# A change to a kernel

A Trainium2 kernel in raw Bass. Each change is traced through the code before it is run; then its result is given, and at the end why.

## The inputs

From the reference program:

~~~python
kernel_name = 'mk_adaln_d1_jaxref_r2_370ba4'
~~~

The reference program's inputs, by name, type and shape:

~~~text
L0_attn_x: float32 [8, 2048, 512]
L0_attn_time_decay: float32 [512]
L0_attn_time_first: float32 [512]
L0_attn_Wk: float32 [512, 512]
L0_attn_Wv: float32 [512, 512]
L0_attn_Wr: float32 [512, 512]
L0_attn_Wo: float32 [512, 512]
L0_attn_ln_gamma: float32 [512]
L0_attn_ln_beta: float32 [512]
L0_ffn_router_w0: float32 [512, 32]
L0_ffn_wg0: float32 [32, 512, 256]
L0_ffn_wu0: float32 [32, 512, 256]
L0_ffn_wd0: float32 [32, 256, 512]
L0_ffn_router_w1: float32 [512, 32]
L0_ffn_wg1: float32 [32, 512, 256]
L0_ffn_wu1: float32 [32, 512, 256]
L0_ffn_wd1: float32 [32, 256, 512]
L0_c: float32 [8, 512]
L0_wmod: float32 [512, 3072]
~~~

## The kernel

This version passes the check below. Parts that the changes do not touch are left out, as marked.

~~~python
from contextlib import ExitStack
import concourse.bass as bass
import concourse.mybir as mybir
P = 128
F32 = mybir.dt.float32
F32R = mybir.dt.float32r
BF16 = mybir.dt.bfloat16
U32 = mybir.dt.uint32
ALU = mybir.AluOpType
ACT = mybir.ActivationFunctionType
AX_X = mybir.AxisListType.X
EPS = 1e-5
TT = 512
TJ = TT // P
BANK = 512
NBANK = 8
CA1, SA, CB1, SB, GA, GBH = range(6)
PROJ = ((0, 1, 2), (8, 9, 10), (11, 12, 13), (18, 20, 21))
OUTP, RANK, BACKT, LOGIT, FRONTT = 3, 7, 14, 19, 22
GROUPS = 26
def wait(eng, sem, value):
    if isinstance(value, int) and value <= 0:
        return
    eng.wait_ge(sem, value)
# ... lines 25 to 28 left out
    for sem, value in waits:
# ... lines 30 to 55 left out
        return (b * SPLITS + done) * 32
    return b * (SPLITS * 32) + done * 32
PARTS = ((0, 2048), (1024, 3072), (4096, 5120))
def build(nc, x, vec, wkvr, wo, rw, wex, cT, wmod, out):
    B, T, C = x.shape
    N = B * T
    KC = C // P
    STEPS = N // TT
    SPB = T // TT
    G, E = 2, rw.shape[1] // 2
    GE = G * E
    H = 256
    WROW = KC * 2 * H + (H // P) * C
    ROWS = GE * N // P
    TILES = 2 * N // P + E
    SLOTS = G * TILES
    COLS = -(-SLOTS // P)
    assert SPB == 4 and KC == 4 and C == BANK and TILES % 8 == 0 and N % P == 0 and E == B * 4
    assert GROUPS * SPB % NBANK == 0 and SPLITS == 3 * 4 and WROW == 3 * 1024
    xf = x.rearrange("b t c -> (b t) c")
    mod_d = nc.dram_tensor("mod_d", (B, 6 * C), F32, kind="Internal").ap()
    h2g_d = nc.dram_tensor("h2g_d", (N + P, 2 * C), F32, kind="Internal").ap()
    list_d = nc.dram_tensor("list_d", ((ROWS + 1) * P, 2), F32, kind="Internal").ap()
    wsp_d = nc.dram_tensor("wsp_d", (GE * P, 2 * WROW), F32, kind="Internal").ap()
    with ExitStack() as whole:
        ident = whole.enter_context(nc.sbuf_tensor("ident", [P, P], F32))
        ps = whole.enter_context(nc.psum_tensor("ps", [P, NBANK, BANK], F32))
        base = whole.enter_context(nc.sbuf_tensor("base", [P, GE], F32))
        first_entry = whole.enter_context(nc.sbuf_tensor("first_entry", [P, GE], F32))
        with nc.cleanup_on_exit():
            stage_a(nc, locals())
        stage_c(nc, locals())
def stage_a(nc, L):
    B, KC, GE, E, G, C = L["B"], L["KC"], L["GE"], L["E"], L["G"], L["C"]
    N, wex, out = L["N"], L["wex"], L["out"]
    ps, ident, base, first_entry = L["ps"], L["ident"], L["base"], L["first_entry"]
    xf, mod_d, h2g_d, list_d, wsp_d = L["xf"], L["mod_d"], L["h2g_d"], L["list_d"], L["wsp_d"]
    ROWS = L["ROWS"]
    R = TJ * G
    with ExitStack() as ctx:
        def sb(name, shape, dt=F32):
            return ctx.enter_context(nc.sbuf_tensor(name, shape, dt))
        def sem(name):
            return nc.alloc_semaphore(name)
        xin = sb("xin", [P, 4, TJ, C])
        hb = sb("hb", [P, TJ, C])
# ... lines 102 to 104 left out
        wTh = sb("wTh", [P, 3, KC, C], F32R)
        wTl = sb("wTl", [P, 3, KC, C], F32R)
        woh = sb("woh", [P, KC, C], F32R)
        wol = sb("wol", [P, KC, C], F32R)
# ... lines 109 to 119 left out
        h2 = sb("h2", [P, TJ, C])
        sraw = sb("sraw", [P, 2, 1024])
        shigh = sb("shigh", [P, 1024], F32R)
        sidx = sb("sidx", [P, 2, R * 2], U32)
# ... lines 124 to 127 left out
        i8 = sb("i8", [P, R, 8], U32)
# ... lines 129 to 137 left out
        mod = sb("mod", [P, 5, C])
        iota = sb("iota", [P, E])
# ... lines 140 to 147 left out
        half = sb("half", [P, TJ])
# ... lines 149 to 156 left out
        listed, zeroed = sem("listed"), sem("zeroed")
# ... lines 158 to 192 left out
        def bank(s, q):
            return ps[:, (s * GROUPS + q) % NBANK, :]
# ... lines 195 to 199 left out
        def bank_free(pe, b, s, q):
            at = s * GROUPS + q - NBANK
            while isinstance(b, int) and at > -GROUPS and not worked(4 * b + at // GROUPS, at % GROUPS):
                at -= NBANK
            s0, q0 = at // GROUPS, at % GROUPS
            if q0 == LOGIT:
                who, m, v, s0 = lg_copied, 1, 1, s0 - 1
            elif BACKT <= q0 < BACKT + KC:
                who, m, v, s0 = h2T_copied, 4, q0 - BACKT + 1, s0 - 1
            elif q0 >= FRONTT:
                who, m, v, s0 = x_split, 4, q0 - FRONTT + 1, s0 + 1
            elif q0 == RANK:
                who, m, v, s0 = base_moved, 1, 1, s0 - 2
            elif OUTP <= q0 < RANK:
# ... lines 214 to 220 left out
        def _(sp):
# ... lines 222 to 231 left out
            def store_h2(b, s):
                wait(sp, h2_ready, cnt(b, s, 4, 4))
                row = b * (4 * TT) + s * TT
                sp.dma_start(h2g_d[bass.ds(row, TT), 0:C].rearrange("(j p) c -> p j c", p=P), h2[:]
                             ).then_inc(h2_out, 16)
            def spread_gate(b):
                sp.dma_start(h2g_d[bass.ds(b * (4 * TT), 4 * TT), C:2 * C],
                             mod_d[bass.ds(b, 1), GBH * C:(GBH + 1) * C].to_broadcast([4 * TT, C])
                             ).then_inc(gb_out, 16)
            def load_mod(b, first, n, sem_):
                sp.dma_start(mod[:, first:first + n, :].rearrange("p r c -> p (r c)"),
                             mod_d[bass.ds(b, 1), first * C:(first + n) * C].to_broadcast([P, n * C])
# ... lines 244 to 285 left out
                if s == 0 and not first:
                    wait(sp, h2_ready, cnt(b, -1, 4, 4))
                    load_mod(b, CB1, 2, modb_in)
                for j in jobs[2:]:
                    stored(j)
                    loaded(j)
                if s == 3:
                    spread_gate(b)
            load_x(0, 0)
            load_mod(0, CA1, 2, modf_in)
            load_x(0, 1)
            load_mod(0, CB1, 2, modb_in)
            load_mod(0, GA, 1, ga_in)
            stage_in(0, 0)
            stage_in(0, 1)
            rows = list_d[0:ROWS * P, :].rearrange("(p a n) c -> p a (n c)", p=P, n=8 * P)
            pattern = h2T[:].rearrange("p k t -> p (k t)")
            sp.dma_start(rows, pattern.unsqueeze(1).to_broadcast([P, ROWS // (8 * P), 8 * P * 2])).then_inc(listed, 16)
            sp.dma_start(list_d[ROWS * P:(ROWS + 1) * P, :].rearrange("n c -> (n c)").unsqueeze(0),
                         pattern[0:1, 0:2 * P]).then_inc(listed, 16)
            zero = hit[:].rearrange("p k r e -> p (k r e)")
            for half in range(2):
                sp.dma_start(h2g_d[N:N + P, half * C:(half + 1) * C], zero).then_inc(zeroed, 16)
            sp.dma_start(out[N:N + P, :], zero).then_inc(zeroed, 16)
            for s in range(4):
                step(0, s, True)
            with sp.Fori(1, B) as b:
                for s in range(4):
                    step(b, s, False)
            store_x1(B, -1)
            store_h2(B, -1)
            stage_out(B - 1, JOBS - 1)
            sp.wait_ge(x1_out, 16 * 4 * B)
            sp.wait_ge(h2_out, 16 * 4 * B)
            sp.wait_ge(gb_out, 16 * B)
            sp.wait_ge(stg_out, 32 * SPLITS * B)
            for par in range(2):
                sp.wait_ge(x_in[par], 16 * (B + 1))
                sp.wait_ge(x_in[2 + par], 16 * B)
            sp.wait_ge(modf_in, 16 * (B + 1))
            sp.wait_ge(ga_in, 16 * (B + 1))
            sp.wait_ge(stg_in[0], 16 * (JOBS // 2 * B + 1))
            sp.wait_ge(stg_in[1], 16 * (JOBS // 2 * B))
        @block.tensor
        def _(pe):
            def split3(o, lh, ll, rh, rl, first, last):
                nc.tensor.matmul(o, lh, rh, start=first, stop=False)
                nc.tensor.matmul(o, lh, rl, start=False, stop=False)
                return nc.tensor.matmul(o, ll, rh, start=False, stop=last)
            def project(b, s, dc, parts=(0, 1, 2)):
                d = slice(dc * P, (dc + 1) * P)
                for w in parts:
                    q = PROJ[dc][w]
                    bank_free(pe, b, s, q)
                    for k in range(KC):
                        if dc == 0 and w == 0:
                            pe.wait_ge(x_split, cnt(b, s, 4, k + 1))
                        last = split3(bank(s, q), wTh[:, w, k, d], wTl[:, w, k, d],
                                      xTh[:, k, :], xTl[:, k, :], k == 0, k == KC - 1)
                    last.then_inc(proj_done, 1)
            def back(b, s):
                pe.wait_ge(h2_ready, cnt(b, s - 1, 4, 4))
                for k in range(KC):
                    bank_free(pe, b, s, BACKT + k)
                    for j in range(TJ):
                        last = nc.tensor.transpose(bank(s, BACKT + k)[:, j * P:(j + 1) * P],
                                                   h2[:, j, k * P:(k + 1) * P], ident[:])
                    last.then_inc(backT_done, 1)
            def logits(b, s):
                bank_free(pe, b, s, LOGIT)
                pe.wait_ge(h2T_copied, cnt(b, s - 1, 4, 4))
                for j in range(TJ):
                    for k in range(KC):
                        last = nc.tensor.matmul(bank(s, LOGIT)[:, j * GE:(j + 1) * GE],
                                                h2T[:, k, j * P:(j + 1) * P], rws[:, k, :],
                                                start=(k == 0), stop=(k == KC - 1))
                last.then_inc(logit_done, 1)
            def front(b, s):
                pe.wait_ge(z_ready, cnt(b, s + 1, 4, 4))
                for k in range(KC):
                    bank_free(pe, b, s, FRONTT + k)
                    for j in range(TJ):
                        last = nc.tensor.transpose(bank(s, FRONTT + k)[:, j * P:(j + 1) * P],
                                                   hb[:, j, k * P:(k + 1) * P], ident[:])
                    last.then_inc(frontT_done, 1)
            def output(b, s):
# ... lines 372 to 374 left out
                for j in range(TJ):
                    t = slice(j * P, (j + 1) * P)
                    bank_free(pe, b, s, OUTP + j)
                    for k in range(KC):
                        last = split3(bank(s, OUTP + j), sTh[:, k, t], sTl[:, k, t],
                                      woh[:, k, :], wol[:, k, :], k == 0, k == KC - 1)
                    last.then_inc(out_done, 1)
            def ranks(b, s):
# ... lines 383 to 389 left out
                for j in range(TJ):
                    last = nc.tensor.matmul(o[:, TJ * GE:(TJ + 1) * GE], oneb[:], hits[:, j, :],
                                            start=(j == 0), stop=(j == TJ - 1))
                last.then_inc(rank_done, 1)
# ... lines 394 to 515 left out
        def _(pool):
            def rstd(var_sem, var, per_done, rs, done, b, s):
                pool.wait_ge(var_sem, cnt(b, s, 1, 1))
                wait(pool, per_done, cnt(b, s - 1, 4, 4))
                nc.gpsimd.tensor_tensor(rs[:], var[:], half[:], ALU.pow).then_inc(done, 1)
            def receive(b, s, dc):
                pool.wait_ge(wkv_ready, cnt(b, s, 4, dc + 1))
                pool.wait_ge(r_sig, cnt(b, s, 4, dc + 1))
                nc.gpsimd.tensor_tensor(sg[:, dc % 2, :], sg[:, dc % 2, :], aa[:, dc % 2, :], ALU.mult
                                        ).then_inc(s_ready, 1)
            def scale_wo(b, j):
# ... lines 527 to 529 left out
                half = sraw[:, j].rearrange("p (k d) -> p k d", k=2)
                nc.gpsimd.tensor_tensor(half, half, mod[:, GA:GA + 1, :].to_broadcast([P, 2, C]),
                                        ALU.mult).then_inc(wo_scaled, 1)
# ... lines 533 to 544 left out
            def scatter(b, s, first, last):
# ... lines 546 to 549 left out
                for i in range(first, last):
                    nc.gpsimd.indirect_dma_start(
                        out=list_d, out_offset=bass.IndirectOffsetOnAxis(ap=sidx[:, s % 2, i:i + 1], axis=0),
                        in_=pairs[:, s % 2, i, :], in_offset=None).then_inc(scattered[s % 2], 16)
# ... lines 554 to 600 left out
        def _(dve):
            V = nc.vector
            def norm_front(b, s, part):
                u = s % 4
                if part == 0:
# ... lines 606 to 615 left out
                    V.tensor_scalar(vaf[:], mvf[:, :, 1], EPS, None, ALU.add).then_inc(f_var, 1)
                elif part == 1:
# ... lines 618 to 621 left out
                    for j in range(TJ):
                        V.scalar_tensor_tensor(out=hb[:, j, :], in0=xin[:, u, j, :], scalar=mvf[:, j, 0:1],
                                               in1=mod[:, CA1, :], op0=ALU.subtract, op1=ALU.mult).then_inc(h_half, 1)
                elif part == 2:
                    dve.wait_ge(f_rstd, cnt(b, s, 1, 1))
                    for j in range(TJ):
                        dve.wait_ge(h_half, cnt(b, s, 4, j + 1))
                        V.scalar_tensor_tensor(out=hb[:, j, :], in0=hb[:, j, :], scalar=rsf[:, j:j + 1],
                                               in1=mod[:, SA, :], op0=ALU.mult, op1=ALU.add).then_inc(h_ready, 1)
# ... lines 631 to 640 left out
                    V.tensor_scalar(vag[:], mvg[:, :, 1], EPS, None, ALU.add).then_inc(g_var, 1)
                else:
                    dve.wait_ge(g_rstd, cnt(b, s, 1, 1))
                    wait(dve, z_ready, cnt(b, s - 1, 4, 4))
                    V.scalar_tensor_tensor(out=nmg[:], in0=mvg[:, :, 0], scalar=-1.0, in1=rsg[:],
                                           op0=ALU.mult, op1=ALU.mult).then_inc(g_nm, 1)
# ... lines 647 to 651 left out
            def chunk(b, s, dc):
# ... lines 653 to 656 left out
                V.scalar_tensor_tensor(out=kv[:], in0=bank(s, PROJ[dc][1]), scalar=bias[:, 1, dc:dc + 1],
                                       in1=kb[:], op0=ALU.add, op1=ALU.mult).then_inc(kv_ready, 1)
# ... lines 659 to 666 left out
                V.scalar_tensor_tensor(out=wk[:], in0=kv[:], scalar=gs[:, dc, s:s + 1],
                                       in1=pw[:, dc, :], op0=ALU.mult, op1=ALU.mult).then_inc(wk_ready, 1)
                dve.wait_ge(wk_ready, cnt(b, s, 4, dc + 1))
                dve.wait_ge(carry, cnt(b, s, 4, dc + 1))
                V.tensor_tensor_scan(cs[:, 1:TT + 1], ones[:, 0:1].to_broadcast([P, TT]), wk[:],
                                     cs[:, 0:1], ALU.mult, ALU.add).then_inc(scan, 1)
# ... lines 673 to 675 left out
                V.scalar_tensor_tensor(out=aa[:, u, :], in0=kv[:], scalar=tfc[:, dc:dc + 1],
                                       in1=cs[:, 0:TT], op0=ALU.mult, op1=ALU.add).then_inc(wkv_ready, 1)
            def residual(b, s):
                u = s % 4
                for j in range(TJ):
                    dve.wait_ge(out_done, cnt(b, s, 4, j + 1))
                    V.tensor_tensor(xin[:, u, j, :], bank(s + 1, OUTP + j), xin[:, u, j, :],
                                    ALU.add).then_inc(x1_ready, 1)
# ... lines 684 to 692 left out
                V.tensor_scalar(vab[:], mvb[:, :, 1], EPS, None, ALU.add).then_inc(b_var, 1)
            def modulate(b, s):
# ... lines 695 to 698 left out
                for j in range(TJ):
                    V.scalar_tensor_tensor(out=h2[:, j, :], in0=xin[:, s % 4, j, :], scalar=mvb[:, j, 0:1],
                                           in1=mod[:, CB1, :], op0=ALU.subtract, op1=ALU.mult).then_inc(h2_half, 1)
                dve.wait_ge(b_rstd, cnt(b, s, 1, 1))
                for j in range(TJ):
                    dve.wait_ge(h2_half, cnt(b, s, 4, j + 1))
                    V.scalar_tensor_tensor(out=h2[:, j, :], in0=h2[:, j, :], scalar=rsb[:, j:j + 1],
                                           in1=mod[:, SB, :], op0=ALU.mult, op1=ALU.add).then_inc(h2_ready, 1)
            def topk(b, s):
                for r in range(R):
                    if r == 0:
                        gate(dve, (lg_copied, cnt(b, s, 1, 1)),
                             (top_idx, cnt(b, s - 1, 8, 8)), (top_kept, cnt(b, s - 1, 2, 2)))
                    V.max(m8[:, r, :], lgt[:, r, :]).then_inc(top_max, 1)
                for r in range(R):
                    gate(dve, (top_max, cnt(b, s, 8, r + 1)), (idx_f, cnt(b, s - 1, 1, 1)))
                    V.max_index(i8[:, r, :], m8[:, r, :], lgt[:, r, :]).then_inc(top_idx, 1)
                wait(dve, exped, cnt(b, s - 1, 9, 9))
                V.tensor_scalar(nm[:], m8[:, :, 0], -1.0, None, ALU.mult).then_inc(top_kept, 1)
                V.tensor_tensor(d2[:], m8[:, :, 1], m8[:, :, 0], ALU.subtract).then_inc(top_kept, 1)
                dve.wait_ge(top_idx, cnt(b, s, 8, 8))
                wait(dve, hit_ready, cnt(b, s - 1, 1, 1))
                V.tensor_copy(ixf[:], i8[:, :, 0:2]).then_inc(idx_f, 1)
                dve.wait_ge(idx_f, cnt(b, s, 1, 1))
                wait(dve, at_sum, cnt(b, s - 1, 1, 1))
                if isinstance(b, int) and b == 0 and s == 0:
                    dve.wait_ge(zeroed, 48)
                V.tensor_tensor(hit[:], iota[:].unsqueeze(1).unsqueeze(1).to_broadcast([P, 2, R, E]),
                                ixf[:].rearrange("p r k -> p k r").unsqueeze(3).to_broadcast([P, 2, R, E]),
                                ALU.is_equal).then_inc(hit_ready, 1)
                dve.wait_ge(hit_ready, cnt(b, s, 1, 1))
                wait(dve, rank_done, cnt(b, s - 1, 1, 1))
                V.tensor_tensor(hits[:].rearrange("p j e -> p (j e)"), hit[:, 0].rearrange("p r e -> p (r e)"),
                                hit[:, 1].rearrange("p r e -> p (r e)"), ALU.add).then_inc(hits_ready, 1)
            def place(b, s):
                u = s % 2
                o = bank(s + 2, RANK)
                dve.wait_ge(rank_done, cnt(b, s, 1, 1))
                wait(dve, base_moved, cnt(b, s - 1, 1, 1))
                wait(dve, at_hit, cnt(b, s - 1, 1, 1))
                V.tensor_tensor(qq[:], o[:, 0:TJ * GE].rearrange("p (j e) -> p j e", j=TJ),
                                base[:].unsqueeze(1).to_broadcast([P, TJ, GE]), ALU.add).then_inc(rank_read, 1)
                dve.wait_ge(rank_read, cnt(b, s, 1, 1))
                V.tensor_tensor(base[:], o[:, TJ * GE:(TJ + 1) * GE], base[:], ALU.add).then_inc(base_moved, 1)
                dve.wait_ge(base_moved, cnt(b, s, 1, 1))
                V.tensor_tensor(hit[:].rearrange("p k r e -> p k (r e)"), hit[:].rearrange("p k r e -> p k (r e)"),
                                qq[:].rearrange("p j e -> p (j e)").unsqueeze(1).to_broadcast([P, 2, R * E]),
                                ALU.mult).then_inc(at_hit, 1)
                dve.wait_ge(at_hit, cnt(b, s, 1, 1))
                wait(dve, slot_ready, cnt(b, s - 1, 1, 1))
                V.tensor_reduce(slf[:], hit[:], AX_X, ALU.add).then_inc(at_sum, 1)
# ... lines 750 to 754 left out
                V.tensor_tensor(wv[:, :, 1], e2[:], wv[:, :, 0], ALU.mult).then_inc(w_ready, 1)
                V.tensor_scalar(pairs[:, u, :, 0], pairs[:, u, :, 0], 2.0 * TT, None, ALU.add).then_inc(id_ready, 1)
# ... lines 757 to 791 left out
def setup(nc, L, A):
    B, KC, C, E, GE = L["B"], L["KC"], L["C"], L["E"], L["GE"]
    ps, ident = L["ps"], L["ident"]
    names = ("xin", "hb", "wTh", "wTl", "pw", "gs", "kb", "kv", "wk", "h2", "rws", "iota", "ones", "tri",
             "oneb", "bias", "tdc", "tfc", "gmc", "btc", "half", "hit", "h2T", "pairs", "mod", "aa", "sg")
    (xin, hb, wTh, wTl, pw, gs, kb, kv, wk, h2, rws, iota, ones, tri,
     oneb, bias, tdc, tfc, gmc, btc, half, hit, h2T, pairs, mod, aa, sg) = (A[n] for n in names)
# ... lines 799 to 806 left out
    with ExitStack() as ctx:
        def sem(name):
            return nc.alloc_semaphore(name)
# ... lines 810 to 819 left out
        def _(sp):
# ... lines 821 to 825 left out
            for i in range(6):
                if i >= 3:
                    sp.wait_ge(modded, i - 2)
                sp.dma_start(wm[i % 3], L["wmod"][:, i * C:(i + 1) * C].rearrange("(k p) d -> p k d", p=P)
                             ).then_inc(wm_in[i % 3], 16)
            sp.dma_start(rws[:], L["rw"].rearrange("(k p) e -> p k e", p=P)).then_inc(rw_in, 16)
            for i, r in enumerate(ORDER):
                sp.wait_ge(row_done, i + 1)
                sp.dma_start(L["mod_d"][:, r * C:(r + 1) * C], mrow[i]).then_inc(mod_out, 16)
# ... lines 835 to 837 left out
        def _(pool):
            g = nc.gpsimd
            g.memset(ident[:], 0.0).then_inc(filled, 1)
# ... lines 841 to 843 left out
            g.memset(half[:], -0.5)
# ... lines 845 to 847 left out
            g.iota(pattern[:, :, :, 0], [[0, 8], [1, P]], base=L["N"], channel_multiplier=0,
                   allow_small_or_imprecise_dtypes=True)
            ids = pairs[:].rearrange("p u (j k) c -> p u j k c", j=TJ)[:, :, :, :, 0]
            for u in range(2):
                g.iota(ids[:, u], [[P, TJ], [0, 4]], base=(u - 2) * TT, channel_multiplier=1,
                       allow_small_or_imprecise_dtypes=True)
            for t in (L["base"], L["first_entry"]):
                g.iota(t[:], [[L["N"], GE]], base=0, channel_multiplier=0, allow_small_or_imprecise_dtypes=True)
            g.iota(iota[:], [[1, E]], base=0, channel_multiplier=0, allow_small_or_imprecise_dtypes=True)
            pool.wait_ge(filled, 2)
            g.affine_select(out=ident[:], in_=ident[:], compare_op=ALU.not_equal, fill=1.0, base=0,
                            pattern=[[-1, P]], channel_multiplier=1)
            g.affine_select(out=tri[:], in_=tri[:], compare_op=ALU.is_gt, fill=0.0, base=0,
                            pattern=[[1, P]], channel_multiplier=-1)
# ... lines 862 to 871 left out
        def _(pe):
            for w in range(3):
# ... lines 874 to 876 left out
                for dc in range(KC):
                    for k in range(KC):
                        at = w * KC + dc
                        last = nc.tensor.matmul(ps[:, 6, at:at + 1], raw[w][:, k, dc * P:(dc + 1) * P],
                                                btc[:, k:k + 1], start=(k == 0), stop=(k == KC - 1))
                last.then_inc(biased, 1)
            pe.wait_ge(silu, 1)
            for i in range(6):
                pe.wait_ge(wm_in[i % 3], 16 * (i // 3 + 1))
                for k in range(KC):
                    last = nc.tensor.matmul(ps[0:B, i, :], csil[:, k, :], wm[i % 3][:, k, :],
                                            start=(k == 0), stop=(k == KC - 1))
                last.then_inc(modded, 1)
        @block.vector
        def _(dve):
            V = nc.vector
            n = [0]
            def link(ins):
                n[0] += 1
                ins.then_inc(chain, 1)
                dve.wait_ge(chain, n[0])
            dve.wait_ge(sig, 3)
            V.tensor_tensor(csil, cin, csig, ALU.mult).then_inc(silu, 1)
            for w in range(3):
                dve.wait_ge(raw_in[w], 16)
                dve.wait_ge(biased, w + 1)
                for k in range(KC):
                    V.tensor_scalar(raw[w][:, k, :], raw[w][:, k, :], gmc[:, k:k + 1], None,
                                    ALU.mult).then_inc(scaled, 1)
            V.tensor_copy(bias[:].rearrange("p w k -> p (w k)"), ps[:, 6, 0:3 * KC])
# ... lines 907 to 911 left out
            link(V.tensor_copy(tdn, tdc[:]))
            m = 1
            while m < TT:
                V.tensor_tensor(pw[:, :, m:2 * m], pw[:, :, 0:m], tdn.unsqueeze(2).to_broadcast([P, KC, m]),
                                ALU.mult).then_inc(chain, 1)
                n[0] += 1
                dve.wait_ge(chain, n[0])
                link(V.tensor_tensor(tdn, tdn, tdn, ALU.mult))
                m *= 2
            for i in range(3):
                link(V.tensor_tensor(gs[:, :, i + 1:i + 2], gs[:, :, i:i + 1], tdn.unsqueeze(2), ALU.mult))
            for i, r in enumerate(ORDER):
                dve.wait_ge(modded, i + 1)
                p = ps[0:B, i, :]
                if r in (SA, SB):
                    V.tensor_copy(mrow[i], p).then_inc(row_done, 1)
                elif r in (CA1, CB1):
                    V.tensor_scalar(mrow[i], p, 1.0, None, ALU.add).then_inc(row_done, 1)
                else:
                    sign, size = kv[0:B, :], wk[0:B, :]
                    link(V.tensor_scalar(size, p, -1.0, None, ALU.mult))
                    link(V.tensor_tensor(size, size, p, ALU.max))
                    link(V.tensor_scalar(size, size, 0.25, 0.5 if r == GBH else 1.0, ALU.max, ALU.mult))
                    link(V.tensor_scalar(sign, p, 0.0, 2.0, ALU.is_ge, ALU.mult))
                    V.scalar_tensor_tensor(out=mrow[i], in0=sign, scalar=-1.0, in1=size, op0=ALU.add,
                                           op1=ALU.mult).then_inc(row_done, 1)
                    dve.wait_ge(row_done, i + 1)
def stage_c(nc, L):
    KC, C, H, N, E, GE, G, B = L["KC"], L["C"], L["H"], L["N"], L["E"], L["GE"], L["G"], L["B"]
    ROWS, TILES, SLOTS, COLS = L["ROWS"], L["TILES"], L["SLOTS"], L["COLS"]
    ps, ident, base, first_entry = L["ps"], L["ident"], L["base"], L["first_entry"]
    h2g_d, list_d, wsp_d, wex, out = L["h2g_d"], L["list_d"], L["wsp_d"], L["wex"][1], L["out"]
    HC = H // P
# ... lines 945 to 947 left out
    NIT = SLOTS // 8
    PER = TILES // W
    with ExitStack() as ctx:
        def sb(name, shape, dt=F32):
            return ctx.enter_context(nc.sbuf_tensor(f"c_{name}", shape, dt))
        def sem(name):
            return ctx.enter_context(nc.semaphore(f"c_{name}"))
        cntu = sb("cntu", [P, GE], U32)
        tiles = sb("tiles", [P, GE])
        cum = sb("cum", [P, GE])
        start = sb("start", [P, G])
        ones = sb("ones", [P, 1])
        slot = sb("slot", [P, COLS], U32)
        sgrp = sb("sgrp", [P, COLS])
        sg288 = sb("sg288", [P, COLS])
        loc = sb("loc", [P, COLS], U32)
        lane = sb("lane", [P, COLS], U32)
        deep = sb("deep", [P, COLS])
        place = sb("place", [P, COLS])
        past = sb("past", [P, COLS, GE])
        ended = sb("ended", [P, COLS, GE])
        eidx = sb("eidx", [P, COLS])
        began = sb("began", [P, COLS])
        lim = sb("lim", [P, COLS])
        over = sb("over", [P, COLS])
        row = sb("row", [P, COLS])
        rowu = sb("rowu", [P, COLS], U32)
        lists = sb("lists", [P, COLS, P, 2])
# ... lines 976 to 981 stand in the diff
        xl = sb("xl", [P, 2, KC, P], F32R)
        sil = sb("sil", [P, 2, H])
        hh = sb("hh", [P, 2, H])
        hTh = sb("hTh", [P, 2, HC, P], F32R)
        hTl = sb("hTl", [P, 2, HC, P], F32R)
        yo = sb("yo", [P, 4, C])
        wc = sb("wc", [P, 4])
        stg = sb("stg", [P, 1024])
        sgh = sb("sgh", [P, 1024], F32R)
        numbered, chain, listed, l_in = sem("numbered"), sem("chain"), sem("listed"), sem("l_in")
        t_done, t_idx, t_ws, t_exp = sem("t_done"), sem("t_idx"), sem("t_ws"), sem("t_exp")
        w_gu, w_d = ([sem(f"{n}{u}") for u in range(W)] for n in ("w_gu", "w_d"))
# ... lines 994 to 1000 stand in the diff
        def rnd(it, s, w):
            return it * (8 // w * 16) + (s // w + 1) * 16
        def job(it, k, per=1):
            return it * (3 * per) + (k + 1) * per
        block = ctx.enter_context(nc.Block())
        @block.sync
        def _(sp):
            def expert(n):
                return sp.value_load(eord[0:1, bass.ds(n, 1)], min_val=0, max_val=GE - 1)
            def weights(it, s):
                u = s % W
                n = it * 8 + s
                e = expert(n)
                loads = ((w_gu[u], gu_done, 0, GU), (w_d[u], y_done, GU, GU + 2 * HC * C))
                if isinstance(n, int) and n < W:
                    for sem_, _, a, z in loads:
                        sp.dma_start(wt[:, u, a:z].bitcast(F32), wsp_d[bass.ds(e * P, P), a:z]).then_inc(sem_, 16)
# ... lines 1018 to 1037 left out
                        split_in(it, s // 3)
                    weights(it, s)
                    if splitting and s in (2, 5, 7):
                        split_out(it, s // 3)
            sp.wait_ge(t_exp, 1)
            turn(0, True)
            with sp.Fori(1, E) as it:
                turn(it, True)
            sp.wait_ge(stg_out, E * 3 * 32)
            with sp.Fori(E, NIT) as it:
                turn(it, False)
            for u in range(W):
                sp.wait_ge(w_gu[u], 16 * (SLOTS // W))
                sp.wait_ge(w_d[u], 16 * (SLOTS // W))
        @block.gpsimd
        def _(pool):
            def gather(n):
                nc.gpsimd.indirect_dma_start(
# ... lines 1056 to 1061 stand in the diff
                nc.gpsimd.indirect_dma_start(
                    out=lists[:, c].rearrange("p n c -> p (n c)"), out_offset=None, in_=list_rows,
                    in_offset=bass.IndirectOffsetOnAxis(ap=rowu[:, c:c + 1], axis=0)).then_inc(l_in, 16)
# ... lines 1065 to 1080 stand in the diff
                nc.tensor.matmul(o, lh, rh, start=first, stop=False)
                nc.tensor.matmul(o, lh, rl, start=False, stop=False)
                return nc.tensor.matmul(o, ll, rh, start=False, stop=last)
            def turn_x(it, s):
                r = s % RING
                pe.wait_ge(x_in[r], rnd(it, s, RING))
                wait(pe, x_lo, cp(it, s - 2))
                for k in range(KC):
                    last = nc.tensor.transpose(ps[:, 4 + s % 2, k * P:(k + 1) * P],
                                               xg[:, r, k * P:(k + 1) * P], ident[:])
                last.then_inc(xT_done, 1)
            def gate_up(it, s):
                u, v = s % W, s % 2
                pe.wait_ge(x_lo, cp(it, s))
                pe.wait_ge(w_gu[u], rnd(it, s, W))
                wait(pe, h_ready, cp(it, s - 2))
                for k in range(KC):
                    hi, lo = (wt[:, u, a + k * 2 * H:a + (k + 1) * 2 * H] for a in (0, GU // 2))
                    last = split3(ps[:, v, :], xh[:, v, k, :], xl[:, v, k, :], hi, lo, k == 0, k == KC - 1)
                last.then_inc(gu_done, 1)
            def turn_h(it, s):
# ... lines 1102 to 1104 left out
                for q in range(HC):
                    last = nc.tensor.transpose(ps[:, 2 + v, q * P:(q + 1) * P], hh[:, v, q * P:(q + 1) * P], ident[:])
                last.then_inc(hT_done, 1)
            def down(it, s):
# ... lines 1109 to 1111 left out
                wait(pe, y_ready, cp(it, s - 2))
                for q in range(HC):
                    hi, lo = (wt[:, u, a + q * C:a + (q + 1) * C] for a in (GU, GU + HC * C))
                    last = split3(ps[:, 6 + v, :], hTh[:, v, q, :], hTl[:, v, q, :], hi, lo, q == 0, q == HC - 1)
                last.then_inc(y_done, 1)
            def turn(it, first=False, final=False):
                for s in range(8):
                    gate_up(it, s)
                    if not (first and s == 0):
                        down(it, s - 1) if s else down(it - 1, 7)
                    if not (final and s >= 6):
                        turn_x(it, s + 2)
                    turn_h(it, s)
            pe.wait_ge(l_in, 16 * COLS)
            for k in range(2):
                for c in range(COLS):
                    last = nc.tensor.transpose(ps[:, 2 * k + c // 4, c % 4 * P:(c % 4 + 1) * P], lists[:, c, :, k], ident[:])
                last.then_inc(t_done, 1)
# ... lines 1130 to 1136 stand in the diff
            with pe.Fori(1, NIT - 1) as it:
                turn(it)
            turn(NIT - 1, final=True)
            down(NIT - 1, 7)
        @block.scalar
        def _(act):
            def swish(it, s):
                act.wait_ge(gu_done, cp(it, s))
                wait(act, h_ready, cp(it, s - 2))
                nc.scalar.activation(sil[:, s % 2, :], ps[:, s % 2, 0:H], ACT.Silu).then_inc(silu, 1)
            def xhi(it, s):
                act.wait_ge(xT_done, cp(it, s))
                wait(act, gu_done, cp(it, s - 2))
                nc.scalar.copy(xh[:, s % 2].rearrange("p k t -> p (k t)"), ps[:, 4 + s % 2, :]).then_inc(x_hi, 1)
            def hhi(it, s):
                act.wait_ge(hT_done, cp(it, s))
                wait(act, y_done, cp(it, s - 2))
                nc.scalar.copy(hTh[:, s % 2].rearrange("p q t -> p (q t)"), ps[:, 2 + s % 2, 0:H]).then_inc(h_hi, 1)
            def weight(it, s):
                wait(act, y_ready, cp(it, s - 4))
                nc.scalar.copy(wc[:, s % 4:s % 4 + 1], ws[:, bass.ds(it * 8 + s, 1)]).then_inc(wc_ready, 1)
# ... lines 1158 to 1179 left out
        def _(dve):
            V = nc.vector
            n = [0]
            def link(ins):
                n[0] += 1
                ins.then_inc(chain, 1)
                dve.wait_ge(chain, n[0])
            def find_lists():
                V.memset(ones[:], 1.0)
                link(V.tensor_tensor(tiles[:], base[:], first_entry[:], ALU.subtract))
                link(V.tensor_scalar(tiles[:], tiles[:], P - 1.0, None, ALU.add))
                link(V.tensor_copy(cntu[:], tiles[:]))
                link(V.tensor_scalar(cntu[:], cntu[:], 7, None, ALU.logical_shift_right))
                for g in range(G):
                    last = V.memset(start[:, g:g + 1], 1.0 * g * TILES)
                link(last)
                link(V.tensor_copy(tiles[:], cntu[:]))
                for g in range(G):
                    last = V.tensor_tensor_scan(cum[:, g * E:(g + 1) * E], ones[:, 0:1].to_broadcast([P, E]),
                                                tiles[:, g * E:(g + 1) * E], start[:, g:g + 1], ALU.mult, ALU.add)
                dve.wait_ge(numbered, 1)
                link(V.tensor_scalar(sgrp[:], slot[:], 1.0 * TILES, None, ALU.is_ge))
                link(V.tensor_scalar(sg288[:], sgrp[:], 1.0 * TILES, None, ALU.mult))
                V.tensor_scalar(lim[:], sgrp[:], 1.0 * E, E - 1.0, ALU.mult, ALU.add)
                link(V.tensor_tensor(loc[:], slot[:], sg288[:], ALU.subtract))
                V.tensor_scalar(lane[:], loc[:], W - 1, None, ALU.bitwise_and)
                link(V.tensor_scalar(loc[:], loc[:], 2, None, ALU.logical_shift_right))
                link(V.tensor_copy(deep[:], loc[:]))
                link(V.tensor_tensor(deep[:], deep[:], sg288[:], ALU.add))
                link(V.scalar_tensor_tensor(out=place[:], in0=lane[:], scalar=1.0 * PER, in1=deep[:],
                                            op0=ALU.mult, op1=ALU.add))
                cumb = cum[:].unsqueeze(1).to_broadcast([P, COLS, GE])
                link(V.tensor_tensor(past[:], cumb, place[:].unsqueeze(2).to_broadcast([P, COLS, GE]), ALU.is_le))
                V.tensor_reduce(eidx[:], past[:], AX_X, ALU.add)
                link(V.tensor_tensor(ended[:], past[:], cumb, ALU.mult))
                link(V.tensor_reduce(began[:], ended[:], AX_X, ALU.max))
                V.tensor_tensor(over[:], eidx[:], lim[:], ALU.is_gt)
                link(V.tensor_tensor(began[:], began[:], sg288[:], ALU.max))
                link(V.tensor_tensor(began[:], place[:], began[:], ALU.subtract))
                link(V.scalar_tensor_tensor(out=row[:], in0=eidx[:], scalar=1.0 * (N // P), in1=began[:],
                                            op0=ALU.mult, op1=ALU.add))
                link(V.scalar_tensor_tensor(out=row[:], in0=over[:], scalar=2.0 * ROWS, in1=row[:],
                                            op0=ALU.mult, op1=ALU.add))
                link(V.tensor_scalar(row[:], row[:], 1.0 * ROWS, None, ALU.min))
                V.tensor_tensor(eidx[:], eidx[:], lim[:], ALU.min)
                V.tensor_copy(rowu[:], row[:]).then_inc(listed, 1)
# ... lines 1226 to 1237 stand in the diff
                wait(dve, hT_done, cp(it, s - 2))
                V.tensor_tensor(hh[:, v, :], ps[:, v, H:2 * H], sil[:, v, :], ALU.mult).then_inc(h_ready, 1)
            def xlo(it, s):
                dve.wait_ge(x_hi, cp(it, s))
                V.tensor_tensor(xl[:, s % 2].rearrange("p k t -> p (k t)"), ps[:, 4 + s % 2, :],
                                xh[:, s % 2].rearrange("p k t -> p (k t)").bitcast(F32), ALU.subtract).then_inc(x_lo, 1)
            def hlo(it, s):
                dve.wait_ge(h_hi, cp(it, s))
                V.tensor_tensor(hTl[:, s % 2].rearrange("p q t -> p (q t)"), ps[:, 2 + s % 2, 0:H],
                                hTh[:, s % 2].rearrange("p q t -> p (q t)").bitcast(F32), ALU.subtract).then_inc(h_lo, 1)
# ... lines 1248 to 1254 stand in the diff
                dve.wait_ge(stg_hi, job(it, k))
                V.tensor_tensor(stg[:].bitcast(F32R), stg[:], sgh[:].bitcast(F32), ALU.subtract).then_inc(stg_lo, 1)
            def turn(it, first=False, splitting=False, final=False):
                for s in range(8):
                    hidden(it, s)
                    if not (first and s == 0):
                        weigh(it, s - 1) if s else weigh(it - 1, 7)
                    if not (final and s >= 6):
                        xlo(it, s + 2)
                    hlo(it, s)
                    if splitting and s in (0, 3, 6):
                        stage_lo(it, s // 3)
            find_lists()
            keep_lists()
            xlo(0, 0)
            xlo(0, 1)
            turn(0, first=True, splitting=True)
# ... lines 1272 to 1277 left out
def kernel(**inputs):
# ... lines 1279 to 1283 left out
    E, C, H = a["L0_ffn_wg0"].shape
    KC, HC = C // P, H // P
    def experts(i):
        wg, wu = (a[f"L0_ffn_{n}{i}"].reshape(E, KC, P, H) for n in ("wg", "wu"))
        gu = np.stack([wg, wu], axis=3).transpose(0, 2, 1, 3, 4).reshape(E * P, KC * 2 * H)
        wd = a[f"L0_ffn_wd{i}"].reshape(E, HC, P, C).transpose(0, 2, 1, 3).reshape(E * P, HC * C)
        return np.concatenate([gu, wd], axis=1)
    arrays = {
        "x": x,
        "vec": np.stack([a[f"L0_attn_{n}"].reshape(KC, P).T
                         for n in ("time_decay", "time_first", "ln_gamma", "ln_beta")]),
        "wkvr": np.stack([a[f"L0_attn_W{n}"].T for n in "kvr"]),
        "wo": a["L0_attn_Wo"].T,
        "rw": np.concatenate([a["L0_ffn_router_w0"], a["L0_ffn_router_w1"]], axis=1),
        "wex0": experts(0),
        "wex1": experts(1),
        "cT": a["L0_c"].T.reshape(KC, P, -1).transpose(1, 0, 2).reshape(P, -1),
        "wmod": a["L0_wmod"],
    }
    arrays = {n: np.ascontiguousarray(v) for n, v in arrays.items()}
    nc = bacc.Bacc("TRN2", target_bir_lowering=False, num_devices=1)
    t = {n: nc.dram_tensor(n, v.shape, mybir.dt.from_np(v.dtype), kind="ExternalInput").ap()
         for n, v in arrays.items()}
    out = nc.dram_tensor("out", (x.shape[0] * x.shape[1] + P, C), mybir.dt.from_np(x.dtype), kind="ExternalOutput").ap()
    build(nc, t["x"], t["vec"], t["wkvr"], t["wo"], t["rw"],
          [t["wex0"], t["wex1"]], t["cT"], t["wmod"], out)
    r = run_bass_kernel_spmd(nc, [arrays], core_ids=[0])
    return r.results[0]["out"][:x.shape[0] * x.shape[1]].reshape(x.shape)
~~~

## The check

Each version is built for the chip and then run in the instruction-level simulator with its race detector on. The run must end, and the outputs must be finite and agree with the reference within bounds. A version can fail by a data race, a semaphore race, a deadlock, NaN or inf, wrong values, a read of memory that it has not written, or a refusal by the build. The simulator fills memory that was never written with NaN and refuses most reads of bytes that still belong to an earlier tile.

## Change 1, to the kernel above

~~~diff
--- before.py
+++ after.py
@@ -976,6 +976,13 @@
         idx = sb("idx", [P, COLS * P], U32)
         ws = sb("ws", [P, COLS * P])
         eord = sb("eord", [1, COLS * P], U32)
+        cand = sb("cand", [P, COLS, P])
+        tmax = sb("tmax", [P, COLS])
+        emin = sb("emin", [1, COLS * P])
+        emax = sb("emax", [1, COLS * P])
+        meet = sb("meet", [1, 2, COLS * P])
+        before = sb("before", [1, COLS * P])
+        must = sb("must", [1, COLS * P], U32)
         wt = sb("wt", [P, W, 2 * KC * 2 * H + 2 * HC * C], F32R)
         xg = sb("xg", [P, RING, 2 * C])
         xh = sb("xh", [P, 2, KC, P], F32R)
@@ -994,7 +1001,8 @@
         x_in = [sem(f"x_in{r}") for r in range(RING)]
         xT_done, gu_done, hT_done, y_done = sem("xT_done"), sem("gu_done"), sem("hT_done"), sem("y_done")
         x_hi, x_lo, silu, h_ready, h_hi, h_lo = (sem(n) for n in ("x_hi", "x_lo", "silu", "h_ready", "h_hi", "h_lo"))
-        wc_ready, y_ready, added = sem("wc_ready"), sem("y_ready"), sem("added")
+        wc_ready, y_ready, added = sem("wc_ready"), sem("y_ready"), [sem("added0"), sem("added1")]
+        t_max, t_must = sem("t_max"), sem("t_must")
         stg_in, stg_hi, stg_lo, stg_out = sem("stg_in"), sem("stg_hi"), sem("stg_lo"), sem("stg_out")
         def cp(it, s, k=1):
             return it * 8 + (s + k)
@@ -1056,6 +1064,8 @@
                     out=xg[:, n % RING, :], out_offset=None, in_=h2g_d,
                     in_offset=bass.IndirectOffsetOnAxis(ap=idx[:, n:n + 1], axis=0)).then_inc(x_in[n % RING], 16)
             nc.gpsimd.iota(slot[:], [[P, COLS]], base=0, channel_multiplier=1).then_inc(numbered, 1)
+            nc.gpsimd.iota(before[:], [[16, COLS * P // 2], [0, 2]], base=0, channel_multiplier=0,
+                           allow_small_or_imprecise_dtypes=True).then_inc(numbered, 1)
             list_rows = list_d.rearrange("(r n) c -> r (n c)", n=P)
             pool.wait_ge(listed, 1)
             for c in range(COLS):
@@ -1065,16 +1075,22 @@
             pool.wait_ge(t_idx, 1)
             for n in range(RING):
                 gather(n)
+            pool.wait_ge(t_must, 1)
             for n in range(SLOTS):
                 pool.wait_ge(y_ready, n + 1)
-                if n > 0:
-                    pool.wait_ge(added, 16 * n)
+                if n > 2:
+                    pool.wait_ge(added[(n - 1) % 2], pool.value_load(must[0:1, n - 1:n], min_val=16, max_val=8 * SLOTS))
+                elif n > 0:
+                    pool.wait_ge(added[(n - 1) % 2], 16)
+                if n > 1:
+                    pool.wait_ge(added[n % 2], 16 * (n // 2))
                 nc.gpsimd.indirect_dma_start(
                     out=out, out_offset=bass.IndirectOffsetOnAxis(ap=idx[:, n:n + 1], axis=0),
-                    in_=yo[:, n % 4, :], in_offset=None, compute_op=ALU.add).then_inc(added, 16)
+                    in_=yo[:, n % 4, :], in_offset=None, compute_op=ALU.add).then_inc(added[n % 2], 16)
                 if n + RING < SLOTS:
                     gather(n + RING)
-            pool.wait_ge(added, 16 * SLOTS)
+            for par in range(2):
+                pool.wait_ge(added[par], 8 * SLOTS)
         @block.tensor
         def _(pe):
             def split3(o, lh, ll, rh, rl, first, last):
@@ -1130,7 +1146,15 @@
             for c in range(COLS):
                 last = nc.tensor.transpose(ps[0:1, 4 + c // 4, c % 4 * P:(c % 4 + 1) * P], eidx[:, c:c + 1], ident[:])
             last.then_inc(t_done, 1)
+            for c in range(COLS):
+                nc.tensor.transpose(ps[0:1, 6 + c // 4, c % 4 * P:(c % 4 + 1) * P], lists[:, c, 0, 0:1], ident[:])
+            pe.wait_ge(t_max, 1)
+            for c in range(COLS):
+                o = ps[0:1, 5, (1 + c) * P:(2 + c) * P] if c < 3 else ps[0:1, 7, (c - 2) * P:(c - 1) * P]
+                last = nc.tensor.transpose(o, tmax[:, c:c + 1], ident[:])
+            last.then_inc(t_done, 1)
             pe.wait_ge(t_exp, 1)
+            pe.wait_ge(t_must, 1)
             turn_x(0, 0)
             turn_x(0, 1)
             turn(0, first=True)
@@ -1226,12 +1250,26 @@
             def keep_lists():
                 def flat(k):
                     return ps[:, 2 * k:2 * k + 2, :].rearrange("p a b -> p (a b)")[:, 0:COLS * P]
+                dve.wait_ge(l_in, 16 * COLS)
+                link(V.scalar_tensor_tensor(out=cand[:], in0=lists[:, :, :, 0], scalar=1.0 * N, in1=lists[:, :, :, 0],
+                                            op0=ALU.is_lt, op1=ALU.mult))
+                V.tensor_reduce(tmax[:], cand[:], AX_X, ALU.max).then_inc(t_max, 1)
                 dve.wait_ge(t_done, 1)
                 V.tensor_copy(idx[:], flat(0)).then_inc(t_idx, 1)
                 dve.wait_ge(t_done, 2)
                 V.tensor_copy(ws[:], flat(1)).then_inc(t_ws, 1)
-                dve.wait_ge(t_done, 3)
+                dve.wait_ge(t_done, 4)
                 V.tensor_copy(eord[:], flat(2)[0:1, :]).then_inc(t_exp, 1)
+                V.tensor_copy(emin[:], ps[0:1, 6:8, :].rearrange("p a b -> p (a b)")[:, 0:COLS * P])
+                V.tensor_copy(emax[:, 0:3 * P], ps[0:1, 5, P:4 * P])
+                link(V.tensor_copy(emax[:, 3 * P:COLS * P], ps[0:1, 7, P:(COLS - 2) * P]))
+                n1 = COLS * P - 1
+                V.tensor_tensor(meet[:, 0, 0:n1], emin[:, 1:], emax[:, 0:n1], ALU.is_le)
+                link(V.tensor_tensor(meet[:, 1, 0:n1], emin[:, 0:n1], emax[:, 1:], ALU.is_le))
+                link(V.tensor_tensor(meet[:, 0, 0:n1], meet[:, 0, 0:n1], meet[:, 1, 0:n1], ALU.mult))
+                dve.wait_ge(numbered, 2)
+                V.scalar_tensor_tensor(out=must[:, 0:n1], in0=meet[:, 0, 0:n1], scalar=16.0, in1=before[:, 0:n1],
+                                       op0=ALU.mult, op1=ALU.add).then_inc(t_must, 1)
             def hidden(it, s):
                 v = s % 2
                 dve.wait_ge(silu, cp(it, s))
@@ -1248,7 +1286,7 @@
             def weigh(it, s):
                 dve.wait_ge(y_done, cp(it, s))
                 dve.wait_ge(wc_ready, cp(it, s))
-                wait(dve, added, (it * 8 + (s - 3)) * 16)
+                wait(dve, added[s % 2], it * 64 + (s // 2 - 1) * 16)
                 V.scalar_tensor_tensor(out=yo[:, s % 4, :], in0=ps[:, 6 + s % 2, :], scalar=wc[:, s % 4:s % 4 + 1],
                                        in1=xg[:, s % RING, C:2 * C], op0=ALU.mult, op1=ALU.mult).then_inc(y_ready, 1)
             def stage_lo(it, k):
~~~

### Trace

1. The hunks, in order.
 - Hunk 1: new SBUF tensors `cand`, `tmax`, `emin`, `emax`, `meet`, `before`, `must`.
 - Hunk 2: `added` becomes two semaphores; `t_max` and `t_must` are new.
 - Hunk 3: a second Pool iota fills `before` and increments `numbered`.
 - Hunk 4: scatter-adds into `out` wait by parity, and on a loaded `must` value.
 - Hunk 5: PE adds transposes into banks 5, 6 and 7, a fourth `t_done`, and waits on `t_max` and `t_must`.
 - Hunk 6: `keep_lists` computes ranges, `meet` and `must`.
 - Hunk 7: `weigh` waits on `added[s % 2]`.

2. Sizes. `sg288` names TILES = 288, which fits B = 8: N = 16384, E = 32, 2·128 + 32 = 288. Then SLOTS = 576, COLS = 5, COLS·P = 640. Growth per partition is 2560 for `cand`, 20 for `tmax`, 4·2560 for `emin`, `emax`, `before` and `must`, and 5120 for `meet`: 17,940 bytes. `wt` is 4·6144·4 = 98,304 with W = 4. Even with an eight-deep `xg` ring (32 KiB) the stage stays some KiB below the 208 KiB that the Trainium skill's SBUF page gives as usable. Space closes, subject to the omitted value of RING.

3. `before` by hand: pattern `[[16, 320], [0, 2]]` gives 16·(i // 2). Does the added increment spoil `dve.wait_ge(numbered, 1)`? The iota of `slot` is issued first and `before` second; DVE waits for 2 before it reads `before`. The first wait needs `slot`, the earlier instruction of the same engine. Closed.

4. PE banks. `lists` goes to banks 0 to 3. `eidx` fills bank 4 and columns 0:128 of bank 5. The `emin` transposes fill bank 6 and columns 0:128 of bank 7. For `tmax`, c = 0, 1, 2 land in bank 5 columns 128:512, and c = 3, 4 in bank 7 columns 128:384. No columns collide, and these transposes do not accumulate. DVE reads banks 4 to 7 only after `t_done` 4, the last PE write, while its earlier reads use banks 0 to 3. Could PE reuse a bank early? `turn_x(0, 0)` follows `pe.wait_ge(t_must, 1)`, behind all the DVE copies in order. Closed.

5. Deadlock over `t_max`? DVE issues it after `l_in`, which Pool supplies after `listed`, and needs no `t_done` first. PE reaches its wait after three `t_done` increments. Pool waits for `t_must` only after the first gathers, which need `t_idx`. No cycle.

6. `keep_lists` values. `cand` is linked before `tmax` reads it. `emin` and the first `emax` part precede the linked copy of the second. `meet[:, 0]` precedes the linked `meet[:, 1]`, and the product is linked before `must`. Element 639 of `must` stays unwritten, but the largest load is index 574. All operands of the small ops lie on partition 0.

7. The bounds of `value_load`. At n = 3, `must[2]` is 16 or 32, so `min_val=16` holds. At n = 575, `must[574]` is 16·287 plus 0 or 16, at most 4608 = 8·576. The value fits.

8. Semaphore values. Slot 3 waits for `added[1]` ≥ 16 (slot 1), and for `added[0]` ≥ 16 or 32 by `meet`. Slot 100 waits for `added[0]` ≥ 800, which is slots 0 to 98, and `added[1]` ≥ 784 or 800. Can increments of slot 99 satisfy a wait meant for 97? Slot 99 issued only after 97 was complete, so at most one DMA per semaphore is in flight. Closed, and the end value is 4608 on each.

9. `weigh`: slot 8·it + s rewrites `yo[:, s % 4]`, read by the scatter four slots back. At it = 0, s = 4 the wait is 16 on `added[0]`: slot 0. At it = 1, s = 0 it is 48: slots 0, 2, 4. At it = 71, s = 7 it is 4544 + 32 = 4576 on `added[1]`: up to slot 571. Each is the needed slot. `xg` reuse still hangs on `y_ready`.

10. Does `meet` cover every row two neighbouring scatters share? For real tokens the range test covers them: `emin[i+1] <= emax[i]` and its mirror, if entry 0 is the smallest id. The ranking lines are partly omitted, but the ids and `tri` point to token order. Two slots apart is always ordered.

11. The padding rows. Lists start from `g.iota(pattern[:, :, :, 0], [[0, 8], [1, P]], base=L["N"], ...)`, so unfilled entry k holds N + k, and the extra row ROWS holds N to N + 127. `cand` multiplies by `id < N`, so those ids become 0 in `tmax`. An empty tile has `emin` = 16384 and `emax` = 0, so `meet` is 0 with any neighbour.

12. Are such neighbours likely? `place` puts lane·72 + (loc >> 2) in the slot, so consecutive slots come from four distant places. Empty tiles sit at the end of lane 3, commonly about 16 per group when loads are even. Each stands beside lane 2 and lane 0 tiles, and about one tile in nine is an expert's partly filled last. A partial tile with fill f adds to `out` rows N + f to N + 127, while the empty one adds to N to N + 127. With `meet` = 0, `must` omits the preceding slot, so both accumulates touch the same DRAM rows with nothing between them.

13. What does this do? The Trainium skill's DMA page says an accumulating DMA reads its destination and writes it later with nothing holding the bytes, and that DMAs of one queue are not ordered. The old `pool.wait_ge(added, 16 * n)` ordered them. Values are probably safe: `kernel` cuts the rows past N off, and the padding rows of `h2g_d` were zeroed. The access itself remains an unordered overlap, provided that the detector resolves indirect rows. The stage A scatters into `list_d` run in one loop with no wait between, so whole-tensor treatment of an indirect destination is unlikely.

14. Weighing: counts, banks and parity waits hold. The one fault found is the pair of overlapping padding-row accumulates, met whenever an empty or partial tile neighbours another. Its values are discarded, so it could only show as a data race in DRAM; if the detector orders one queue's scatters or ignores indirect rows, the version passes. The forecast leans narrowly to the race.

Verdict before the run: it fails with a data race (chance of passing: 48 in 100).

### Result

The version failed with a data race.

~~~text
RaceCondition: Single-core race (core 0)
READ(out) without proper synchronization with prior op WRITE(out) that updates c_added1 to 1920, but this READ only waited on c_added1 >= 1904 since its last clear or decrement (4096 increments before that are not counted). Both are SDMA packets (numbered per (queue, engine) ring, over the whole run, in the order their producers registered them): prior is packet #1003 on SWDGE queue 0 (qPoolDynamic) engine 8; current is packet #1005 on SWDGE queue 0 (qPoolDynamic) engine 8: same ring (engine 8), but no packet from #1003 up to (not including) #1005 carries DMB, and a bit on the later packet its [cut]
Prior Instruction I-13465 :  PL DMACopy out=[dt.float32@out_set:[[512, 16512], [1, 512]]] in=[dt.float32@c_yo_set+1536:[[2048, 128], [1, 512]], dt.uint32@c_idx_set+239:[[640, 128], [1, 1]], R[Pool_last_index_13463]] queue=qPoolDynamic mode=Copy oob_is_err=True cce_op=AluOpType.add single_packet=False ant_dge_precooked=False  update:S[c_added1]+=16
Current Instruction I-13483 :  PL DMACopy out=[dt.float32@out_set:[[512, 16512], [1, 512]]] in=[dt.float32@c_yo_set:[[2048, 128], [1, 512]], dt.uint32@c_idx_set+240:[[640, 128], [1, 1]], R[Pool_last_index_13481]] queue=qPoolDynamic mode=Copy oob_is_err=True cce_op=AluOpType.add single_packet=False ant_dge_precooked=False  update:S[c_added0]+=16
~~~

## Trying a fix

Steps 11 to 13 found it. Slot 240 waits for `must[239]`: 1904 where `meet` is 0, 1920 where it is 1. Slot 239 has `place` 275, likely an empty tile, and slot 240 likely a partial one. `tmax` must include padding ids. The message is cut at its end.

~~~diff
--- before.py
+++ after.py
@@ -977,5 +977,4 @@
         ws = sb("ws", [P, COLS * P])
         eord = sb("eord", [1, COLS * P], U32)
-        cand = sb("cand", [P, COLS, P])
         tmax = sb("tmax", [P, COLS])
         emin = sb("emin", [1, COLS * P])
@@ -1252,7 +1251,5 @@
                     return ps[:, 2 * k:2 * k + 2, :].rearrange("p a b -> p (a b)")[:, 0:COLS * P]
                 dve.wait_ge(l_in, 16 * COLS)
-                link(V.scalar_tensor_tensor(out=cand[:], in0=lists[:, :, :, 0], scalar=1.0 * N, in1=lists[:, :, :, 0],
-                                            op0=ALU.is_lt, op1=ALU.mult))
-                V.tensor_reduce(tmax[:], cand[:], AX_X, ALU.max).then_inc(t_max, 1)
+                V.tensor_reduce(tmax[:], lists[:, :, :, 0], AX_X, ALU.max).then_inc(t_max, 1)
                 dve.wait_ge(t_done, 1)
                 V.tensor_copy(idx[:], flat(0)).then_inc(t_idx, 1)
~~~

Each range now spans every id that a slot scatters to, so an empty or partial tile reaches N + 127 and meets any other tile with padding. Full tiles that share no range stay unordered. The extra meets only raise some waits by 16, to counts already issued, and SBUF shrinks by 2560 bytes per partition. What remains is the assumption that entry 0 holds the smallest id, which rests on partly omitted ranking lines, and faults later in the run. Chance of passing: 84 in 100.

The patched version passed the check.

The run confirms that ordering slots with shared padding rows removes the reported race and that no second fault shows in the simulator; the patched version was not run on a chip. It cures the overlap and keeps the parity waits. It orders slightly more than needed: a partial tile now also meets a full neighbour with only later ids. Such a pair may no longer be in flight together. "Likely an empty tile" and "a partial one" guess at unseen data.

## Why change 1 failed

The deciding rule is in the Trainium skill's DMA page: nothing holds the bytes between an accumulate's read and its write, and one queue does not order a later DMA's read or write after an earlier DMA's write. Before the change, `pool.wait_ge(added, 16 * n)` waited for all earlier scatters, so padding rows needed no overlap test. On a chip (not run) a lost add would lose zero: the padding rows of `h2g_d` are zeroed, and `kernel` cuts these rows off.

The trace in hindsight. The trace's forecast was right, and step 12 decided it with the empty tiles of lane 3 beside lane 0. The counts of steps 2, 7, 8 and 9 hold when recounted: 17,940 bytes, `must[574]` 4592 or 4608, slot 571 at 4576, and 4608 on each semaphore at the end. "Whenever" in step 14 is too wide: two partly filled neighbours whose real ranges meet have `meet` = 1 and stay ordered. The message settles one doubt of steps 13 and 14: the detector did not order these scatters by their queue. The pass of the patched version, which changes only the upper end of ranges with padding, bears out the other, that the detector resolves indirect rows: it let pairs without a common row stay unordered, if the data, which is not printed, left pairs with `meet` = 0. The fill of the two tiles and the W = 4 of step 2 rest on data or lines left out, though `lane` and the shift by 2 support the latter.

To carry over. When a full wait between accumulating scatters is replaced by a computed overlap test, check that the test covers every destination row, padding rows included, and not only the rows kept in the result.
